# Moving the variance epsilon to VectorE and splitting the last graph's normalisation and store by chunk between VectorE and ScalarE

A Trainium2 kernel in raw Bass, reviewed for correctness before it was run.

## The reference

~~~python
import numpy as np
import jax
import jax.numpy as jnp
def _softmax(x, axis=-1):
    return jax.nn.softmax(x, axis=axis)
def _gelu(x):
    return jax.nn.gelu(x, approximate=True)
def _silu(x):
    return jax.nn.silu(x)
def _sigmoid(x):
    return jax.nn.sigmoid(x)
def _layernorm(x, axis=-1, eps=1e-05):
    m = jnp.mean(x, axis=axis, keepdims=True)
    v = jnp.var(x, axis=axis, keepdims=True)
    return (x - m) / jnp.sqrt(v + eps)
def _scatter_add(tgt, idx, src, axis=0):
    return tgt.at[idx].add(src)
def _segment_sum(src, seg, n):
    return jax.ops.segment_sum(src, seg, n)
kernel_name = 'mk_adj_resnorm_d1_adj_r2_edb0d5'
def setup_inputs(seed: int=0):
    np.random.seed(seed)
    _w = jnp.asarray
    def _rec_inputs():
        import jax
        import jax.numpy as jnp
        _gk = jax.random.key(seed)
        x = -0.0005207 + 1.001 * jax.random.normal(jax.random.fold_in(_gk, 1), (16, 512, 128), jnp.float32)
        _w = (1.0 + jnp.arange(512, dtype=jnp.float32)) ** (-0.5)
        _w = _w / _w.mean()
        _pij = jnp.clip(0.00390625 * _w[:, None] * _w[None, :], 0.0, 1.0)
        _a = jax.random.uniform(jax.random.fold_in(_gk, 2), (16, 512, 512)) < _pij
        _a = jnp.logical_or(_a, jnp.swapaxes(_a, -1, -2))
        _a = jnp.logical_or(_a, jnp.eye(512, dtype=bool))
        _af = _a.astype(jnp.float32)
        _af = _af * jax.random.uniform(jax.random.fold_in(_gk, 3), (16, 512, 512), jnp.float32, 0.05, 1)
        adj = _af
        return (x, adj)
    x, adj = _rec_inputs()
    def _L0_gnn_setup():
        import jax, jax.numpy as jnp
        import numpy as np
        B, N, F = (8, 512, 128)
        OUT, REL = (128, 16)
        NADJ = 7
        key = jax.random.key(seed)
        k0, k1, k2, k3, k4 = jax.random.split(key, 5)
        features = jax.random.normal(k0, (B, N, F), dtype=jnp.float32)
        A1 = jax.random.uniform(k1, (B, N, N), dtype=jnp.float32)
        A2 = jax.random.uniform(k2, (B, N, N), dtype=jnp.float32)
        W = jax.random.normal(k3, (NADJ, F + REL, OUT), dtype=jnp.float32) * 0.05
        W_edges = jnp.ones((NADJ, REL), dtype=jnp.float32)
        b = jax.random.uniform(k4, (N, OUT), dtype=jnp.float32, minval=-0.05, maxval=0.05)
        return {'features': features, 'A1': A1, 'A2': A2, 'W': W, 'W_edges': W_edges, 'b': b}
    _L0_gnn_all = _L0_gnn_setup()
    _L0_gnn_in = {k: v for k, v in _L0_gnn_all.items() if k in ('W', 'W_edges', 'b')}
    del _L0_gnn_all
    return {'x': x, 'adj': adj, 'L0_gnn_W': _L0_gnn_in['W'], 'L0_gnn_W_edges': _L0_gnn_in['W_edges'], 'L0_gnn_b': _L0_gnn_in['b']}
def reference(x, adj, L0_gnn_W, L0_gnn_W_edges, L0_gnn_b):
    import jax
    import jax.numpy as jnp
    def _L0_gnn_ref(features, A1, A2, W, W_edges, b):
        import jax, jax.numpy as jnp
        import numpy as np
        B, N, F = (8, 512, 128)
        OUT, REL = (128, 16)
        NADJ = 7
        eye = jnp.zeros_like(A1) + jnp.eye(N, dtype=A1.dtype)
        shifted = jnp.roll(eye, 1, axis=0)
        A_fwd = [A1, A2, shifted]
        A_list = A_fwd + [jnp.swapaxes(a, 1, 2) for a in A_fwd]
        A_list.append(eye)
        A = jnp.stack(A_list, axis=0)
        HW = jnp.einsum('bnf,rfo->rbno', features, W[:, :F]) + jnp.einsum('rd,rdo->ro', W_edges, W[:, F:])[:, None, None, :]
        AHW = jnp.einsum('rbnm,rbmo->rbno', A, HW)
        out = jnp.max(AHW, axis=0) + b
        return out
    x = _layernorm(x + _L0_gnn_ref(x, adj, adj, L0_gnn_W, L0_gnn_W_edges, L0_gnn_b), axis=-1)
    return x
_drawn_inputs = setup_inputs
def setup_inputs(seed=0):
    import zlib
    import numpy as np
    out = dict(_drawn_inputs(seed))
    spreads = {'L0_gnn_W_edges': (1.0, 0.2)}
    factors = {}
    for name, (base, spread) in spreads.items():
        noise = np.random.default_rng([zlib.crc32(name.encode()), seed]).standard_normal(out[name].shape)
        drawn = base * np.exp(spread * noise) if base else spread * noise
        out[name] = jnp.asarray(drawn.astype(out[name].dtype))
    for name, factor in factors.items():
        out[name] = (out[name] * factor).astype(out[name].dtype)
    return out
~~~

## The kernel before

This version passed the check below.

~~~python
from contextlib import ExitStack
import concourse.bass as bass
from concourse import mybir
F32 = mybir.dt.float32
F32R = mybir.dt.float32r
ACT = mybir.ActivationFunctionType
ALU = mybir.AluOpType
P = 128
ROWS = 24
EPS = 1e-5
X_RELS, Z_RELS, Y_RELS = (2, 5, 6), (3, 4), (0, 1)
RELS = X_RELS + Z_RELS + Y_RELS
OUTER = Y_RELS + Z_RELS
Q = 32
ON_VECTOR, ON_GPSIMD, EXACT = (0, 1), (2, 3), ()
def graph_layer(nc, x, adj, W, W_edges, b, tables_d, out):
    GRAPHS, NODES, FEAT = x.shape
    N_REL, K_ALL, OUT = W.shape
    EDGE = K_ALL - FEAT
    C = NODES // P
    NR = len(RELS)
    assert FEAT == P and OUT == P and NODES == 512 and GRAPHS % 2 == 0
    x_d = x.rearrange("g (q k c) f -> g q c k f", q=4, c=Q)
    adj_d = adj.rearrange("g (q k c) m -> g q c k m", q=4, c=Q)
    out_d = out.rearrange("g (q k c) f -> g q c k f", q=4, c=Q)
    bias_d = b.rearrange("(q k c) o -> q c k o", q=4, c=Q)
    blocks_d = adj.rearrange("g (i r) (q m) -> g q r i m", r=Q, q=4)
    ctx = ExitStack()
    with ctx:
        def sb(name, shape, dt=F32):
            return ctx.enter_context(nc.sbuf_tensor(name, shape, dt))
        def bank(name):
            return ctx.enter_context(nc.psum_tensor(name, [P, 512], F32))
        def sem(name):
            return ctx.enter_context(nc.semaphore(name))
        tables = sb("tables", [P, 3 * P + C + 1])
        ident = tables[:, 0:P]
        side_mask = tables[0:EDGE, P:3 * P].rearrange("p (s n) -> p s n", s=2)
        chunk_mask = tables[:, 3 * P:3 * P + C]
        lo_rows = tables[:, 3 * P + C:3 * P + C + 1]
        w = sb("w", [P, N_REL, OUT])
        w_hi = sb("w_hi", [P, N_REL, OUT], F32R)
        w_lo = sb("w_lo", [P, N_REL, OUT], F32R)
        w_edge = sb("w_edge", [EDGE, N_REL, OUT])
        edges = sb("edges", [EDGE, N_REL])
        edge_lhs = sb("edge_lhs", [EDGE, len(OUTER), P])
        c_hi = sb("c_hi", [P, len(OUTER), OUT], F32R)
        c_rows = sb("c_rows", [P, len(OUTER), OUT], F32R)
        c_col = sb("c_col", [P, len(X_RELS)])
        bias = sb("bias", [P, C, OUT])
        eps = sb("eps", [P, C])
        neg_half = sb("neg_half", [P, C])
        zeros = sb("zeros", [P, 2 * C])
        blocks = [sb(f"blocks{n}", [P, NODES // Q, P]) for n in range(2)]
        at = [sb(f"at{n}", [P, C, NODES]) for n in range(2)]
        a = [sb(f"a{n}", [P, C, NODES]) for n in range(2)]
        a_hi = [sb(f"a_hi{n}", [P, C, NODES], F32R) for n in range(2)]
        a_lo = [sb(f"a_lo{n}", [P, C, NODES], F32R) for n in range(2)]
        at_hi = [sb(f"at_hi{n}", [P, C, NODES], F32R) for n in range(2)]
        at_lo = [sb(f"at_lo{n}", [P, C, NODES], F32R) for n in range(2)]
        xs = [sb(f"xs{n}", [P, C, FEAT]) for n in range(2)]
        x_hi = [sb(f"x_hi{n}", [P, C, FEAT], F32R) for n in range(2)]
        x_lo = [sb(f"x_lo{n}", [P, C, FEAT], F32R) for n in range(2)]
        xt_hi = [sb(f"xt_hi{n}", [P, NODES], F32R) for n in range(2)]
        xt_lo = [sb(f"xt_lo{n}", [P, NODES], F32R) for n in range(2)]
        xb = [sb(f"xb{n}", [P, C, FEAT]) for n in range(2)]
        sums = [sb(f"sums{n}", [P, 2 * C]) for n in range(2)]
        sum_parts = [sb(f"sum_parts{n}", [P, P]) for n in range(2)]
        o = [sb(f"o{n}", [P, C, OUT]) for n in range(2)]
        sums_hi = sb("sums_hi", [P, 2 * C], F32R)
        sum_rows = sb("sum_rows", [P, NODES], F32R)
        zt_hi = sb("zt_hi", [P, NODES], F32R)
        zt_lo = sb("zt_lo", [P, NODES], F32R)
        yt_hi = sb("yt_hi", [P, NODES], F32R)
        yt_lo = sb("yt_lo", [P, NODES], F32R)
        best = sb("best", [P, NODES])
        best_by_chunk = sb("best_by_chunk", [P, NODES])
        t = sb("t", [P, C, OUT])
        stats = sb("stats", [P, C, 6])
        mean_var = sb("mean_var", [P, C, 2])
        var_eps = sb("var_eps", [P, C])
        rstd = sb("rstd", [P, C])
        shift = sb("shift", [P, C])
        z_ps, y_ps = bank("z_ps"), bank("y_ps")
        rel_ps = [bank(f"rel_ps{n}") for n in range(4)]
        xt_ps = bank("xt_ps")
        misc_ps = bank("misc_ps")
        tables_in = sem("tables_in")
        w_in = sem("w_in")
        bias_in = sem("bias_in")
        edges_in = sem("edges_in")
        x_in = [sem("x_in0"), sem("x_in1")]
        a_in = [sem("a_in0"), sem("a_in1")]
        blocks_in = [sem("blocks_in0"), sem("blocks_in1")]
        stored = [sem("stored0"), sem("stored1")]
        w_hi_done = sem("w_hi_done")
        w_lo_done = sem("w_lo_done")
        pads_zero = sem("pads_zero")
        edge_lhs_done = sem("edge_lhs_done")
        c_mm = sem("c_mm")
        c_hi_done = sem("c_hi_done")
        c_done = sem("c_done")
        a_hi_done = sem("a_hi_done")
        a_lo_done = sem("a_lo_done")
        at_tr = sem("at_tr")
        at_hi_done = sem("at_hi_done")
        at_lo_v = sem("at_lo_v")
        at_lo_g = sem("at_lo_g")
        x_hi_done = sem("x_hi_done")
        x_lo_done = sem("x_lo_done")
        xb_done = sem("xb_done")
        xt_tr = sem("xt_tr")
        xt_hi_done = sem("xt_hi_done")
        xt_lo_done = sem("xt_lo_done")
        sums_hi_done = sem("sums_hi_done")
        parts_done = sem("parts_done")
        sums_tr = sem("sums_tr")
        sum_rows_done = sem("sum_rows_done")
        z_mm = sem("z_mm")
        zt_hi_done = sem("zt_hi_done")
        zt_lo_done = sem("zt_lo_done")
        y_mm = sem("y_mm")
        yt_hi_done = sem("yt_hi_done")
        yt_lo_done = sem("yt_lo_done")
        rel_mm = sem("rel_mm")
        first_done = sem("first_done")
        max_done = sem("max_done")
        back_tr = sem("back_tr")
        t_done = sem("t_done")
        stats_done = sem("stats_done")
        mean_done = sem("mean_done")
        var_done = sem("var_done")
        rstd_done = sem("rstd_done")
        shift_done = sem("shift_done")
        o_done = sem("o_done")
        block = ctx.enter_context(nc.Block())
        def after(eng, s, value):
            if not isinstance(value, int) or value > 0:
                eng.wait_ge(s, value)
        def graphs(eng, step):
            step(0, 0, True, False)
            with eng.Fori(0, GRAPHS // 2 - 1) as h:
                step(h, 1, True, True)
                step(h + 1, 0, True, True)
            step(GRAPHS // 2 - 1, 1, False, True)
        def following(half, odd):
            return (half + 1, 0) if odd else (half, 1)
        @block.sync
        def _(sp):
            def four(dst, src, s):
                for q in range(4):
                    sp.dma_start(dst[q * Q:(q + 1) * Q], src[q]).then_inc(s, 16)
            def load(half, odd, graph, graph_2=False):
                after(sp, a_hi_done, C * (graph - 1))
                after(sp, a_lo_done, C * (graph - 2))
                if graph_2:
                    sp.wait_ge(z_mm, 1)
                four(a[odd], adj_d[graph], a_in[odd])
                after(sp, at_tr, C * (graph - 1))
                four(blocks[odd], blocks_d[graph], blocks_in[odd])
                after(sp, x_lo_done, graph - 2)
                after(sp, xt_tr, graph - 1)
                after(sp, xb_done, graph - 1)
                after(sp, y_mm, graph - 1)
                four(xs[odd], x_d[graph], x_in[odd])
            def store(half, odd, graph):
                after(sp, o_done, C * (graph + 1))
                for q in range(4):
                    sp.dma_start(out_d[graph][q], o[odd][q * Q:(q + 1) * Q]).then_inc(stored[odd], 16)
            four(xs[0], x_d[0], x_in[0])
            four(a[0], adj_d[0], a_in[0])
            four(blocks[0], blocks_d[0], blocks_in[0])
            sp.dma_start(w[:], W[:, 0:FEAT, :].rearrange("r f o -> f r o")).then_inc(w_in, 16)
            load(0, 1, 1)
            four(bias, bias_d, bias_in)
            load(1, 0, 2, graph_2=True)
            with sp.Fori(0, GRAPHS // 2 - 2) as h:
                load(h + 1, 1, 2 * h + 3)
                store(h, 0, 2 * h)
                load(h + 2, 0, 2 * h + 4)
                store(h, 1, 2 * h + 1)
            last = GRAPHS // 2 - 1
            load(last, 1, 2 * last + 1)
            for graph in range(2 * last - 2, GRAPHS):
                store(graph // 2, graph % 2, graph)
            for s in stored:
                sp.wait_ge(s, 64 * (GRAPHS // 2))
        @block.scalar
        def _(act):
            def split_a(half, odd, j):
                g = 2 * half + odd
                if j == 0:
                    act.wait_ge(a_in[odd], 64 * (half + 1))
                    after(act, z_mm, g - 1)
                    after(act, parts_done, 2 * (g - 1))
                act.activation(a_hi[odd][:, j, :], a[odd][:, j, :], ACT.Copy,
                               accum_out=sums[odd][:, j:j + 1]).then_inc(a_hi_done, 1)
            def split_at(half, odd, k):
                g = 2 * half + odd
                act.wait_ge(at_tr, C * g + k + 1)
                if k == 0:
                    after(act, y_mm, g - 1)
                    after(act, parts_done, 2 * (g - 1))
                act.activation(at_hi[odd][:, k, :], at[odd][:, k, :], ACT.Copy,
                               accum_out=sums[odd][:, C + k:C + k + 1]).then_inc(at_hi_done, 1)
            def split_xt(half, odd):
                act.wait_ge(xt_tr, 2 * half + odd + 1)
                act.activation(xt_hi[odd][:], xt_ps[:], ACT.Copy).then_inc(xt_hi_done, 1)
            def round_x(half, odd):
                act.wait_ge(x_in[odd], 64 * (half + 1))
                after(act, y_mm, 2 * half + odd - 1)
                act.activation(x_hi[odd][:], xs[odd][:], ACT.Copy).then_inc(x_hi_done, 1)
            def normalize(half, odd):
                g = 2 * half + odd
                act.wait_ge(shift_done, g + 1)
                after(act, stored[odd], 64 * half)
                for j in range(C):
                    act.activation(o[odd][:, j, :], t[:, j, :], ACT.Identity, bias=shift[:, j:j + 1],
                                   scale=rstd[:, j:j + 1]).then_inc(o_done, 1)
            split_xt(0, 0)
            for j in range(C):
                split_a(0, 0, j)
            act.wait_ge(w_in, 16)
            act.activation(w_hi[:], w[:], ACT.Copy).then_inc(w_hi_done, 1)
            for k in range(C):
                split_at(0, 0, k)
            def split_z(g):
                act.wait_ge(z_mm, g + 1)
                act.activation(zt_hi[:], z_ps[:], ACT.Copy).then_inc(zt_hi_done, 1)
            def split_y(g):
                act.wait_ge(y_mm, g + 1)
                act.activation(yt_hi[:], y_ps[:], ACT.Copy).then_inc(yt_hi_done, 1)
            def spread_sums(g):
                act.wait_ge(sums_tr, g + 1)
                after(act, rel_mm, NR * g)
                for k in range(C):
                    act.activation(sum_rows[:].rearrange("p (q k c) -> p k q c", q=4, k=C)[:, k],
                                   misc_ps[:, 0:P].rearrange("p (q c) -> p q c", q=4), ACT.Copy,
                                   scale=chunk_mask[:, k:k + 1]).then_inc(sum_rows_done, 1)
            def start_max(g):
                act.wait_ge(rel_mm, NR * g + 1)
                act.activation(best[:], rel_ps[0][:], ACT.Identity, bias=c_col[:, 0:1]).then_inc(first_done, 1)
            def step(half, odd, early, late):
                g = 2 * half + odd
                nxt = following(half, odd)
                prev = (half, 0) if odd else (half - 1, 1)
                if not late:
                    split_z(g)
                    for k in range(C):
                        split_a(*nxt, k)
                    round_x(*nxt)
                    split_y(g)
                    act.wait_ge(c_done, 2)
                    start_max(g)
                    spread_sums(g)
                    split_at(*nxt, 0)
                    split_at(*nxt, 1)
                    split_xt(*nxt)
                    split_at(*nxt, 2)
                    split_at(*nxt, 3)
                    return
                if early:
                    split_a(*nxt, 0)
                    round_x(*nxt)
                    split_a(*nxt, 1)
                    split_a(*nxt, 2)
                    split_at(*nxt, 0)
                split_z(g)
                if early:
                    split_a(*nxt, 3)
                    split_at(*nxt, 1)
                spread_sums(g)
                split_y(g)
                start_max(g)
                if early:
                    split_at(*nxt, 2)
                if early:
                    split_xt(*nxt)
                    split_at(*nxt, 3)
                normalize(*prev)
            graphs(act, step)
            normalize(GRAPHS // 2 - 1, 1)
        @block.vector
        def _(dve):
            def transpose_a(half, odd, k):
                g = 2 * half + odd
                if k == 0:
                    dve.wait_ge(blocks_in[odd], 64 * (half + 1))
                    after(dve, at_hi_done, C * (g - 1))
                    after(dve, at_lo_g, len(ON_GPSIMD) * (g - 2))
                    after(dve, at_lo_v, len(ON_VECTOR) * (g - 2))
                    after(dve, y_mm, g - 1)
                dve.transpose(at[odd][:, k, :], blocks[odd][:, :, k * Q:(k + 1) * Q]).then_inc(at_tr, 1)
            def split_at(half, odd, k):
                g = 2 * half + odd
                dve.wait_ge(at_hi_done, C * g + k + 1)
                after(dve, y_mm, g - 1)
                dve.tensor_tensor(at_lo[odd][:, k, :], at[odd][:, k, :], at_hi[odd][:, k, :].bitcast(F32),
                                  ALU.subtract).then_inc(at_lo_v, 1)
            def split_xt(half, odd):
                dve.wait_ge(xt_hi_done, 2 * half + odd + 1)
                dve.tensor_tensor(xt_lo[odd][:], xt_ps[:], xt_hi[odd][:].bitcast(F32),
                                  ALU.subtract).then_inc(xt_lo_done, 1)
            for n in range(2):
                dve.memset(sum_parts[n][:], 0.0).then_inc(pads_zero, 1)
            dve.memset(eps[:], EPS).then_inc(pads_zero, 1)
            dve.memset(neg_half[:], -0.5).then_inc(pads_zero, 1)
            dve.memset(zeros[:], 0.0).then_inc(pads_zero, 1)
            dve.wait_ge(tables_in, 16)
            dve.wait_ge(edges_in, 2 * 16)
            for n, r in enumerate(OUTER):
                dve.tensor_scalar(edge_lhs[:, n, :], side_mask[:, 0 if r in Y_RELS else 1, :], edges[:, r:r + 1],
                                  None, ALU.mult).then_inc(edge_lhs_done, 1)
            split_xt(0, 0)
            for k in range(C):
                transpose_a(0, 0, k)
            dve.wait_ge(c_mm, 1)
            dve.tensor_copy(c_hi[:], misc_ps[:]).then_inc(c_hi_done, 1)
            dve.tensor_copy(c_col[:], xt_ps[:, 0:len(X_RELS)]).then_inc(c_done, 1)
            dve.wait_ge(c_hi_done, 1)
            dve.scalar_tensor_tensor(out=c_rows[:], in0=c_hi[:].bitcast(F32), scalar=lo_rows,
                                     in1=misc_ps[:].rearrange("p (r o) -> p r o", o=OUT),
                                     op0=ALU.mult, op1=ALU.add).then_inc(c_done, 1)
            dve.wait_ge(w_hi_done, 1)
            dve.tensor_tensor(w_lo[:], w[:], w_hi[:].bitcast(F32), ALU.subtract).then_inc(w_lo_done, 1)
            def take_max(g, q):
                dve.wait_ge(rel_mm, NR * g + q + 1)
                if q == 1:
                    dve.wait_ge(first_done, g + 1)
                else:
                    dve.wait_ge(max_done, (NR - 1) * g + q - 1)
                ps = rel_ps[q % 4][:]
                if q < len(X_RELS):
                    op = dve.scalar_tensor_tensor(out=best[:], in0=ps, scalar=c_col[:, q:q + 1], in1=best[:],
                                                  op0=ALU.add, op1=ALU.max)
                elif q < NR - 1:
                    op = dve.tensor_tensor(best[:], ps, best[:], ALU.max)
                else:
                    after(dve, back_tr, g)
                    nodes = "p (q k c) -> p q k c"
                    op = dve.tensor_tensor(best_by_chunk[:].rearrange("p (k q c) -> p q k c", k=C, q=4),
                                           ps.rearrange(nodes, q=4, k=C), best[:].rearrange(nodes, q=4, k=C),
                                           ALU.max)
                op.then_inc(max_done, 1)
            def add_residual(g):
                odd = g[1]
                g = 2 * g[0] + g[1]
                dve.wait_ge(back_tr, g + 1)
                dve.wait_ge(xb_done, g + 1)
                after(dve, o_done, C * g)
                dve.tensor_tensor(t[:], misc_ps[:].rearrange("p (j f) -> p j f", j=C), xb[odd][:],
                                  ALU.add).then_inc(t_done, 1)
                dve.wait_ge(t_done, g + 1)
                after(dve, mean_done, C * g)
                for j in range(C):
                    dve.bn_stats(stats[:, j, :], t[:, j, :]).then_inc(stats_done, 1)
            def wait_stats(half, odd):
                g = 2 * half + odd
                dve.wait_ge(stats_done, C * (g + 1))
            def mean_and_variance():
                for j in range(C):
                    dve.bn_aggr(mean_var[:, j, :], stats[:, j, :]).then_inc(mean_done, 1)
            def negative_shift(half, odd):
                g = 2 * half + odd
                dve.wait_ge(rstd_done, g + 1)
                dve.scalar_tensor_tensor(out=shift[:], in0=mean_var[:, :, 0], scalar=-1.0, in1=rstd[:],
                                         op0=ALU.mult, op1=ALU.mult).then_inc(shift_done, 1)
            def split_z(g):
                dve.wait_ge(zt_hi_done, g + 1)
                dve.tensor_tensor(zt_lo[:], z_ps[:], zt_hi[:].bitcast(F32), ALU.subtract).then_inc(zt_lo_done, 1)
            def split_y(g):
                dve.wait_ge(yt_hi_done, g + 1)
                dve.tensor_tensor(yt_lo[:], y_ps[:], yt_hi[:].bitcast(F32), ALU.subtract).then_inc(yt_lo_done, 1)
            def step(half, odd, early, late):
                g = 2 * half + odd
                nxt = following(half, odd)
                prev = (half, 0) if odd else (half - 1, 1)
                if not late:
                    split_z(g)
                    transpose_a(*nxt, 0)
                    transpose_a(*nxt, 1)
                    split_y(g)
                    take_max(g, 1)
                    take_max(g, 2)
                    take_max(g, 3)
                    transpose_a(*nxt, 2)
                    take_max(g, 4)
                    transpose_a(*nxt, 3)
                    take_max(g, 5)
                    take_max(g, 6)
                    for k in ON_VECTOR:
                        split_at(*nxt, k)
                    split_xt(*nxt)
                    return
                if early:
                    transpose_a(*nxt, 0)
                    transpose_a(*nxt, 1)
                add_residual(prev)
                wait_stats(*prev)
                split_z(g)
                mean_and_variance()
                if early:
                    transpose_a(*nxt, 2)
                    transpose_a(*nxt, 3)
                split_y(g)
                take_max(g, 1)
                negative_shift(*prev)
                take_max(g, 2)
                if early:
                    split_xt(*nxt)
                take_max(g, 3)
                take_max(g, 4)
                take_max(g, 5)
                take_max(g, 6)
                if early:
                    for k in ON_VECTOR:
                        split_at(*nxt, k)
            graphs(dve, step)
            add_residual((GRAPHS // 2 - 1, 1))
            wait_stats(GRAPHS // 2 - 1, 1)
            mean_and_variance()
            negative_shift(GRAPHS // 2 - 1, 1)
        @block.gpsimd
        def _(pool):
            def split_a(half, odd, j):
                g = 2 * half + odd
                pool.wait_ge(a_hi_done, C * g + j + 1)
                if j == 0:
                    after(pool, z_mm, g - 1)
                pool.tensor_tensor(a_lo[odd][:, j, :], a[odd][:, j, :], a_hi[odd][:, j, :].bitcast(F32),
                                   ALU.subtract).then_inc(a_lo_done, 1)
            def split_at(half, odd, k):
                g = 2 * half + odd
                pool.wait_ge(at_hi_done, C * g + k + 1)
                after(pool, y_mm, g - 1)
                pool.tensor_tensor(at_lo[odd][:, k, :], at[odd][:, k, :], at_hi[odd][:, k, :].bitcast(F32),
                                   ALU.subtract).then_inc(at_lo_g, 1)
            def split_x(half, odd):
                g = 2 * half + odd
                pool.wait_ge(x_hi_done, g)
                after(pool, y_mm, g - 1)
                pool.tensor_tensor(x_lo[odd][:], xs[odd][:], x_hi[odd][:].bitcast(F32),
                                   ALU.subtract).then_inc(x_lo_done, 1)
            def split_sums(half, odd):
                g = 2 * half + odd
                n = 2 * C
                pool.wait_ge(a_hi_done, C * (g + 1))
                pool.wait_ge(at_hi_done, C * (g + 1))
                after(pool, parts_done, 2 * g)
                after(pool, sums_tr, g - 1)
                pool.tensor_tensor(sums_hi[:], sums[odd][:], zeros[:], ALU.add).then_inc(sums_hi_done, 1)
                pool.wait_ge(sums_hi_done, g + 1)
                parts = sum_parts[odd][:, 0:4 * n].rearrange("p (b a n) -> p b a n", b=2, n=n)
                pool.tensor_tensor(parts[:, 0, 1, :], sums[odd][:], sums_hi[:].bitcast(F32),
                                   ALU.subtract).then_inc(parts_done, 1)
                pool.tensor_copy(parts[:, :, 0, :],
                                 sums_hi[:].bitcast(F32).rearrange("p (a n) -> p a n", a=1).to_broadcast([P, 2, n])
                                 ).then_inc(parts_done, 1)
            def add_bias(half, odd):
                g = 2 * half + odd
                pool.wait_ge(x_in[odd], 64 * (half + 1))
                after(pool, t_done, g - 1)
                pool.tensor_tensor(xb[odd][:], xs[odd][:], bias[:], ALU.add).then_inc(xb_done, 1)
            def inverse_deviation(half, odd):
                g = 2 * half + odd
                pool.wait_ge(mean_done, C * (g + 1))
                pool.tensor_tensor(var_eps[:], mean_var[:, :, 1], eps[:], ALU.add).then_inc(var_done, 1)
                pool.wait_ge(var_done, g + 1)
                after(pool, o_done, C * g)
                pool.tensor_tensor(rstd[:], var_eps[:], neg_half[:], ALU.pow).then_inc(rstd_done, 1)
            pool.dma_start(tables[:], tables_d).then_inc(tables_in, 16)
            with nc.allow_non_contiguous_dma(reason="112 numbers"):
                pool.dma_start(edges[:], W_edges.rearrange("r d -> d r")).then_inc(edges_in, 16)
            pool.dma_start(w_edge[:], W[:, FEAT:K_ALL, :].rearrange("r d o -> d r o")).then_inc(edges_in, 16)
            pool.wait_ge(pads_zero, 5)
            split_sums(0, 0)
            pool.wait_ge(bias_in, 4 * 16)
            add_bias(0, 0)
            def step(half, odd, early, late):
                nxt = following(half, odd)
                prev = (half, 0) if odd else (half - 1, 1)
                if early:
                    if not late:
                        split_a(*nxt, 0)
                    split_x(*nxt)
                    for j in range(0 if late else 1, C - 1):
                        split_a(*nxt, j)
                if late:
                    inverse_deviation(*prev)
                if early:
                    split_a(*nxt, C - 1)
                    for k in ON_GPSIMD:
                        split_at(*nxt, k)
                    split_sums(*nxt)
                    add_bias(*nxt)
            graphs(pool, step)
            inverse_deviation(GRAPHS // 2 - 1, 1)
        @block.tensor
        def _(pe):
            def transpose_x(half, odd):
                g = 2 * half + odd
                pe.wait_ge(x_in[odd], 64 * (half + 1))
                after(pe, xt_lo_done, g)
                for k in range(C):
                    op = pe.transpose(xt_ps[:].rearrange("p (q k c) -> p k q c", q=4, k=C)[:, k], xs[odd][:, k, :],
                                      ident)
                op.then_inc(xt_tr, 1)
            def transpose_back(g):
                pe.wait_ge(max_done, (NR - 1) * (g + 1))
                for j in range(C):
                    op = pe.transpose(misc_ps[:, j * P:(j + 1) * P],
                                      best_by_chunk[:, j * P:(j + 1) * P], ident)
                op.then_inc(back_tr, 1)
            def transpose_sums(half, odd):
                g = 2 * half + odd
                pe.wait_ge(parts_done, 2 * (g + 1))
                after(pe, t_done, g)
                pe.transpose(misc_ps[:, 0:P], sum_parts[odd][:], ident).then_inc(sums_tr, 1)
            def product(ps, w_parts, v_parts, start, stop):
                (wh, wl), (vh, vl) = w_parts, v_parts
                pe.matmul(ps, wh, vh, start=start, stop=False)
                pe.matmul(ps, wh, vl, start=False, stop=False)
                return pe.matmul(ps, wl, vh, start=False, stop=stop)
            def constants():
                pe.wait_ge(edge_lhs_done, len(OUTER))
                for n, r in enumerate(OUTER):
                    pe.matmul(misc_ps[:, n * OUT:(n + 1) * OUT], edge_lhs[:, n, :], w_edge[:, r, :],
                              start=True, stop=True)
                pe.wait_ge(xt_lo_done, 1)
                for n, r in enumerate(X_RELS):
                    op = pe.matmul(xt_ps[:, n:n + 1], w_edge[:, r, :], edges[:, r:r + 1], start=True, stop=True)
                op.then_inc(c_mm, 1)
            pe.wait_ge(tables_in, 16)
            transpose_x(0, 0)
            def step(half, odd, early, late):
                g = 2 * half + odd
                nxt = following(half, odd)
                if late:
                    pe.wait_ge(x_lo_done, g)
                else:
                    pe.wait_ge(a_in[odd], 64)
                after(pe, zt_lo_done, g)
                for j in range(C):
                    first, last = j == 0, j == C - 1
                    if late:
                        pe.wait_ge(a_lo_done, C * (g - 1) + j + 1)
                        op = product(z_ps[:], (x_hi[odd][:, j, :], x_lo[odd][:, j, :]),
                                     (a_hi[odd][:, j, :], a_lo[odd][:, j, :]), first, last)
                    else:
                        op = pe.matmul(z_ps[:], xs[odd][:, j, :], a[odd][:, j, :], start=first, stop=last)
                    if j == C - 1:
                        op.then_inc(z_mm, 1)
                if late:
                    pe.wait_ge(sum_rows_done, C * g)
                    transpose_back(g - 1)
                else:
                    constants()
                after(pe, yt_lo_done, g)
                for k in range(C):
                    first, last = k == 0, k == C - 1
                    if k in EXACT or not late:
                        pe.wait_ge(at_tr, C * g + k + 1)
                        op = pe.matmul(y_ps[:], xs[odd][:, k, :], at[odd][:, k, :], start=first, stop=last)
                    else:
                        if k in ON_VECTOR:
                            pe.wait_ge(at_lo_v, len(ON_VECTOR) * (g - 1) + ON_VECTOR.index(k) + 1)
                        else:
                            pe.wait_ge(at_lo_g, len(ON_GPSIMD) * (g - 1) + ON_GPSIMD.index(k) + 1)
                        op = product(y_ps[:], (x_hi[odd][:, k, :], x_lo[odd][:, k, :]),
                                     (at_hi[odd][:, k, :], at_lo[odd][:, k, :]), first, last)
                    if k == C - 1:
                        op.then_inc(y_mm, 1)
                    if k == 2 and late:
                        transpose_sums(half, odd)
                if not late:
                    pe.wait_ge(w_lo_done, 1)
                for q, r in enumerate(RELS):
                    if q == 0:
                        after(pe, max_done, (NR - 1) * g)
                    elif q == 4:
                        pe.wait_ge(first_done, g + 1)
                    elif q > 4:
                        pe.wait_ge(max_done, (NR - 1) * g + q - 4)
                    if q == 0:
                        pe.wait_ge(xt_lo_done, g + 1)
                    if r in X_RELS:
                        v_parts = (xt_hi[odd][:], xt_lo[odd][:])
                    elif r in Z_RELS:
                        pe.wait_ge(zt_lo_done, g + 1)
                        pe.wait_ge(sum_rows_done, C * (g + 1))
                        v_parts = (zt_hi[:], zt_lo[:])
                    else:
                        pe.wait_ge(yt_lo_done, g + 1)
                        v_parts = (yt_hi[:], yt_lo[:])
                    ps = rel_ps[q % 4][:]
                    op = product(ps, (w_hi[:, r, :], w_lo[:, r, :]), v_parts, True, r in X_RELS)
                    if r in OUTER:
                        op = pe.matmul(ps, c_rows[:, OUTER.index(r), :], sum_rows[:], start=False, stop=True)
                    op.then_inc(rel_mm, 1)
                    if q == 1 and not late:
                        pe.wait_ge(c_done, 2)
                        transpose_sums(half, odd)
                    if early and q == 1:
                        transpose_x(*nxt)
            graphs(pe, step)
            transpose_back(GRAPHS - 1)
def kernel(x, adj, L0_gnn_W, L0_gnn_W_edges, L0_gnn_b):
    import numpy as np
    import concourse.bacc as bacc
    from concourse.bass_utils import run_bass_kernel_spmd
    row = np.arange(P)
    used = row < ROWS
    sides = np.broadcast_to((used & (row // 4 % 2 == np.arange(2)[:, None])).reshape(1, 2 * P), (P, 2 * P))
    chunks = used[:, None] & (row[:, None] % 4 == np.arange(4))
    lo_rows = -1.0 * (used & (row // 8 == 2))[:, None]
    arrays = {
        "x": x, "adj": adj, "w": L0_gnn_W, "w_edges": L0_gnn_W_edges, "b": L0_gnn_b,
        "tables": np.concatenate([np.eye(P), sides, chunks, lo_rows], axis=1, dtype=np.float32),
    }
    arrays = {f"in_{k}_dram": np.ascontiguousarray(v) for k, v in arrays.items()}
    nc = bacc.Bacc("TRN2", target_bir_lowering=False, num_devices=1)
    args = [nc.dram_tensor(k, v.shape, mybir.dt.from_np(v.dtype), kind="ExternalInput").ap()
            for k, v in arrays.items()]
    out = nc.dram_tensor("out_dram", x.shape, F32, kind="ExternalOutput").ap()
    graph_layer(nc, *args, out)
    r = run_bass_kernel_spmd(nc, [arrays], core_ids=[0])
    return r.results[0]["out_dram"]
~~~

## The change

The change shortens the layer-norm tail. The epsilon is now added on VectorE by `add_eps`, after the variance is aggregated, so GpSimd is left with only the power that gives `rstd`, and the `eps` tensor disappears. For the last graph, where nothing follows to hide the normalisation, chunks 0 and 1 are normalised on VectorE and chunks 2 and 3 on ScalarE. Each chunk is stored as soon as it is ready, under `o_last_done` or `o_done`.

~~~diff
--- before.py
+++ after.py
@@ -12,8 +12,9 @@
 RELS = X_RELS + Z_RELS + Y_RELS
 OUTER = Y_RELS + Z_RELS
 Q = 32
 ON_VECTOR, ON_GPSIMD, EXACT = (0, 1), (2, 3), ()
+LAST_ON_VECTOR, LAST_ON_SCALAR = (0, 1), (2, 3)
 def graph_layer(nc, x, adj, W, W_edges, b, tables_d, out):
     GRAPHS, NODES, FEAT = x.shape
     N_REL, K_ALL, OUT = W.shape
     EDGE = K_ALL - FEAT
@@ -47,9 +48,8 @@
         c_hi = sb("c_hi", [P, len(OUTER), OUT], F32R)
         c_rows = sb("c_rows", [P, len(OUTER), OUT], F32R)
         c_col = sb("c_col", [P, len(X_RELS)])
         bias = sb("bias", [P, C, OUT])
-        eps = sb("eps", [P, C])
         neg_half = sb("neg_half", [P, C])
         zeros = sb("zeros", [P, 2 * C])
         blocks = [sb(f"blocks{n}", [P, NODES // Q, P]) for n in range(2)]
         at = [sb(f"at{n}", [P, C, NODES]) for n in range(2)]
@@ -132,8 +132,9 @@
         var_done = sem("var_done")
         rstd_done = sem("rstd_done")
         shift_done = sem("shift_done")
         o_done = sem("o_done")
+        o_last_done = sem("o_last_done")
         block = ctx.enter_context(nc.Block())
         def after(eng, s, value):
             if not isinstance(value, int) or value > 0:
                 eng.wait_ge(s, value)
@@ -180,10 +181,14 @@
                 load(h + 2, 0, 2 * h + 4)
                 store(h, 1, 2 * h + 1)
             last = GRAPHS // 2 - 1
             load(last, 1, 2 * last + 1)
-            for graph in range(2 * last - 2, GRAPHS):
+            for graph in range(2 * last - 2, GRAPHS - 1):
                 store(graph // 2, graph % 2, graph)
+            for done, before, chunks in ((o_last_done, 0, LAST_ON_VECTOR), (o_done, C * (GRAPHS - 1), LAST_ON_SCALAR)):
+                for n, j in enumerate(chunks):
+                    sp.wait_ge(done, before + n + 1)
+                    sp.dma_start(out_d[GRAPHS - 1][:, :, j], o[1][:, j, :]).then_inc(stored[1], 16)
             for s in stored:
                 sp.wait_ge(s, 64 * (GRAPHS // 2))
         @block.scalar
         def _(act):
@@ -209,13 +214,13 @@
             def round_x(half, odd):
                 act.wait_ge(x_in[odd], 64 * (half + 1))
                 after(act, y_mm, 2 * half + odd - 1)
                 act.activation(x_hi[odd][:], xs[odd][:], ACT.Copy).then_inc(x_hi_done, 1)
-            def normalize(half, odd):
+            def normalize(half, odd, chunks=range(C)):
                 g = 2 * half + odd
                 act.wait_ge(shift_done, g + 1)
                 after(act, stored[odd], 64 * half)
-                for j in range(C):
+                for j in chunks:
                     act.activation(o[odd][:, j, :], t[:, j, :], ACT.Identity, bias=shift[:, j:j + 1],
                                    scale=rstd[:, j:j + 1]).then_inc(o_done, 1)
             split_xt(0, 0)
             for j in range(C):
@@ -278,9 +283,9 @@
                     split_xt(*nxt)
                     split_at(*nxt, 3)
                 normalize(*prev)
             graphs(act, step)
-            normalize(GRAPHS // 2 - 1, 1)
+            normalize(GRAPHS // 2 - 1, 1, LAST_ON_SCALAR)
         @block.vector
         def _(dve):
             def transpose_a(half, odd, k):
                 g = 2 * half + odd
@@ -302,9 +307,8 @@
                 dve.tensor_tensor(xt_lo[odd][:], xt_ps[:], xt_hi[odd][:].bitcast(F32),
                                   ALU.subtract).then_inc(xt_lo_done, 1)
             for n in range(2):
                 dve.memset(sum_parts[n][:], 0.0).then_inc(pads_zero, 1)
-            dve.memset(eps[:], EPS).then_inc(pads_zero, 1)
             dve.memset(neg_half[:], -0.5).then_inc(pads_zero, 1)
             dve.memset(zeros[:], 0.0).then_inc(pads_zero, 1)
             dve.wait_ge(tables_in, 16)
             dve.wait_ge(edges_in, 2 * 16)
@@ -359,8 +363,13 @@
                 dve.wait_ge(stats_done, C * (g + 1))
             def mean_and_variance():
                 for j in range(C):
                     dve.bn_aggr(mean_var[:, j, :], stats[:, j, :]).then_inc(mean_done, 1)
+            def add_eps(half, odd):
+                g = 2 * half + odd
+                dve.wait_ge(mean_done, C * (g + 1))
+                after(dve, rstd_done, g)
+                dve.tensor_scalar(var_eps[:], mean_var[:, :, 1], EPS, None, ALU.add).then_inc(var_done, 1)
             def negative_shift(half, odd):
                 g = 2 * half + odd
                 dve.wait_ge(rstd_done, g + 1)
                 dve.scalar_tensor_tensor(out=shift[:], in0=mean_var[:, :, 0], scalar=-1.0, in1=rstd[:],
@@ -400,8 +409,10 @@
                 split_z(g)
                 mean_and_variance()
                 if early:
                     transpose_a(*nxt, 2)
+                add_eps(*prev)
+                if early:
                     transpose_a(*nxt, 3)
                 split_y(g)
                 take_max(g, 1)
                 negative_shift(*prev)
@@ -418,9 +429,14 @@
             graphs(dve, step)
             add_residual((GRAPHS // 2 - 1, 1))
             wait_stats(GRAPHS // 2 - 1, 1)
             mean_and_variance()
+            add_eps(GRAPHS // 2 - 1, 1)
             negative_shift(GRAPHS // 2 - 1, 1)
+            dve.wait_ge(shift_done, GRAPHS)
+            for j in LAST_ON_VECTOR:
+                dve.tensor_scalar(o[1][:, j, :], t[:, j, :], rstd[:, j:j + 1], shift[:, j:j + 1],
+                                  ALU.mult, ALU.add).then_inc(o_last_done, 1)
         @block.gpsimd
         def _(pool):
             def split_a(half, odd, j):
                 g = 2 * half + odd
@@ -462,18 +478,16 @@
                 after(pool, t_done, g - 1)
                 pool.tensor_tensor(xb[odd][:], xs[odd][:], bias[:], ALU.add).then_inc(xb_done, 1)
             def inverse_deviation(half, odd):
                 g = 2 * half + odd
-                pool.wait_ge(mean_done, C * (g + 1))
-                pool.tensor_tensor(var_eps[:], mean_var[:, :, 1], eps[:], ALU.add).then_inc(var_done, 1)
                 pool.wait_ge(var_done, g + 1)
                 after(pool, o_done, C * g)
                 pool.tensor_tensor(rstd[:], var_eps[:], neg_half[:], ALU.pow).then_inc(rstd_done, 1)
             pool.dma_start(tables[:], tables_d).then_inc(tables_in, 16)
             with nc.allow_non_contiguous_dma(reason="112 numbers"):
                 pool.dma_start(edges[:], W_edges.rearrange("r d -> d r")).then_inc(edges_in, 16)
             pool.dma_start(w_edge[:], W[:, FEAT:K_ALL, :].rearrange("r d o -> d r o")).then_inc(edges_in, 16)
-            pool.wait_ge(pads_zero, 5)
+            pool.wait_ge(pads_zero, 4)
             split_sums(0, 0)
             pool.wait_ge(bias_in, 4 * 16)
             add_bias(0, 0)
             def step(half, odd, early, late):
~~~

## The check

The check is the build for the chip, then a run in the instruction-level simulator with its race detector on. The run must end, and the outputs must be finite and agree with the reference within bounds. The ways it can end:

A. it passes
B. a data race: two accesses to the same memory (SBUF, PSUM or DRAM) that nothing orders, a PSUM bank conflict among them
C. a semaphore race: a wait that different increments can meet, or an increment or clear that is not ordered with a wait and can change what the wait sees
D. deadlock or hang: instructions wait on each other for ever, whether the build finds the cycle, the simulator stops, or the run times out
E. NaN or inf turns up in an output or on the way
F. wrong values: finite, but they differ from the reference by more than the check allows
G. a read of memory that was never written or still holds another tile's data, or an access out of bounds
H. the build refuses the kernel: no space, an operand or instruction that the hardware rules do not allow, or a check of the builder such as low-precision accumulation
I. the chip stops the program with an error

## The review, before the run

Numbers used below: GRAPHS = 16, C = 4, and the last graph is g = 15 with half 7, odd 1.

**Epsilon move**
- `pads_zero`: the remaining memsets are two `sum_parts`, `neg_half` and `zeros`. That makes 4, which matches `pool.wait_ge(pads_zero, 4)`. Nothing else reads `eps`.
- `var_eps`: VectorE writes it and GpSimd reads it after `pool.wait_ge(var_done, g + 1)`. Reuse is guarded by `after(dve, rstd_done, g)`, which means the previous power has finished. Safe.
- `mean_var`: `add_eps` waits for its own `mean_done` at C*(g+1). The next `bn_aggr` follows `add_residual`, whose `o_done` wait at C*g implies the earlier normalise. That in turn implies `shift_done`, `rstd_done` and `var_done`. Safe.
- `rstd`: GpSimd keeps `after(pool, o_done, C * g)`. At g = 15 this is 60, and graphs 0 to 14 supply exactly 60.
- Deadlock: `add_eps(prev)` waits only on VectorE's own means and on an `rstd` that the previous `negative_shift` already needed. GpSimd's `inverse_deviation` then waits on a VectorE instruction that does not depend on later GpSimd work. No cycle.

**Tail counts**
- ScalarE adds only two `o_done` increments for graph 15, for a total of 62. SP waits for 61 and 62, and no wait for 64 remains.
- `o_last_done` reaches 2, and SP waits for 1 and 2.
- `stored[1]` gets seven stores of 64 plus four chunk DMAs of 16, which is 512. The final wait is 64*8 = 512.
- `t`, `rstd` and `shift` are ready for the VectorE instructions through `t_done`, `rstd_done` and `dve.wait_ge(shift_done, GRAPHS)`.
- Numerics: t*rstd + shift is the same formula as the activation.

**DMA shape**
`out_d[GRAPHS - 1][:, :, j]` is [4, 32, 128], while `o[1][:, j, :]` is [128, 128]. Element counts and order agree (q, then c, then f), so the values would be right. Every older DMA here has equal shapes on both sides, so a builder check on shapes is a residual risk.

**Reuse of `o[1]`: the least trusted place**
`o[1]` was last filled for graph 13, and SP stores it with four DMAs that increment `stored[1]`. Their completion is visible as `stored[1]` reaching 7*64 = 448.

In the old code ScalarE alone rewrote `o[1]`, behind `after(act, stored[odd], 64 * half)`, which is 448 at half = 7. The new VectorE loop writes `o[1][:, j, :]` for j = 0, 1 behind `shift_done` only.

Indirect ordering does not supply the missing edge:
- `shift_done` 16 is VectorE's own increment.
- Behind it are `rstd_done` 16, `var_done` 16 and `o_done` 60.
- `o_done` 60 covers the normalise of graph 14, which waited for `stored[0]` at 448. It also covers graph 13's normalise, which waited for `stored[1]` at 384 (stores up to graph 11).
- The only wait for 448 on `stored[1]` before the end is ScalarE's own in the last `normalize`. That runs beside the VectorE writes, and VectorE does not wait on it.
- Issue order on SP proves nothing about completion. The Trainium skill's page "DMA: Bandwidth & Descriptors" says that the completion semaphore is the ordering a kernel has.

So graph 13's DMA read of `o[1]` chunks 0 and 1 and the VectorE write of graph 15 are unordered. In time the store has probably finished long before, so values would look right, but a detector that follows ordering edges should report it.

**Secondary effect**
The early chunk stores also increment `stored[1]`, and they can run while ScalarE still waits for 448. Chunk increments could then stand in for missing increments of graph 13. This is a semaphore race from the same missing wait, and it comes later than the VectorE write. A `dve.wait_ge(stored[1], 64 * (GRAPHS // 2 - 1))` before the loop would close both.

Chances: A 0.16, B 0.56, C 0.10, D 0.02, E 0.01, F 0.02, G 0.01, H 0.11, I 0.01.

Forecast: B

## The result

The version failed with a data race.

~~~text
RaceCondition: Single-core race (core 0)
WRITE(o1) without proper synchronization with prior op READ(o1) that updates stored1 to 400, but this WRITE only waited on stored1 >= 384. The prior op is SDMA packets on HWDGE queue of SP (qSPDynamicHW) engines 0,1,2,3,4,5,6,7,8,9,10,11,12,13,14,15 (#249 on engine 0).
Prior Instruction I-315 :  SP DMACopy wait:S[o_done]>=56 out=[dt.float32@out_dram_set+851968:[[128, 32], [4096, 4], [1, 128]]] in=[dt.float32@o1_set:[[512, 32], [128, 4], [1, 128]]] queue=qSPDynamicHW mode=Copy oob_is_err=True cce_op=AluOpType.bypass single_packet=False ant_dge_precooked=True  update:S[stored1]+=16
Current Instruction I-893 : DVE TensorScalarPtr wait:S[shift_done]>=16 out=[dt.float32@o1_set:[[512, 128], [1, 128]]] in=[dt.float32@t_set:[[512, 128], [1, 128]], dt.float32@rstd_set:[[4, 128], [1, 1]], dt.float32@shift_set:[[4, 128], [1, 1]]] op0=AluOpType.mult reverse0=False op1=AluOpType.add reverse1=False apply_transpose=False is_tensor_scalar_addr=False is_scalar_tensor_tensor=False is_tensor_tensor_scan=False negate_second_output=False  update:S[o_last_done]++1
~~~

## The repair

A later version passed the same check. Against the failing version:

~~~diff
--- before.py
+++ after.py
@@ -432,6 +432,7 @@
             mean_and_variance()
             add_eps(GRAPHS // 2 - 1, 1)
             negative_shift(GRAPHS // 2 - 1, 1)
+            dve.wait_ge(stored[1], 64 * (GRAPHS // 2 - 1))
             dve.wait_ge(shift_done, GRAPHS)
             for j in LAST_ON_VECTOR:
                 dve.tensor_scalar(o[1][:, j, :], t[:, j, :], rstd[:, j:j + 1], shift[:, j:j + 1],
~~~

## Why

**The fault.** The change gives half of the last graph's normalisation to VectorE, but not the guard that protected the destination. Each graph's result goes into `o[odd]`, so graphs 13 and 15 share `o[1]`. SP stores graph 13 from that buffer with four DMAs, each with `.then_inc(stored[odd], 16)`. In the version before, only ScalarE refilled the buffer, behind `after(act, stored[odd], 64 * half)`. At half = 7 that is 448, seven stores of 64.

The new loop `for j in LAST_ON_VECTOR: dve.tensor_scalar(o[1][:, j, :], ...)` has directly in front of it only `dve.wait_ge(shift_done, GRAPHS)`. That wait makes `shift` ready and says nothing about whether `o[1]` is free.

**How the message arises.** I-315 waits for `S[o_done]>=56`, which is C * (13 + 1). It writes to output offset 851968 = 13 * 512 * 128. It is therefore graph 13's store, issued by the tail loop over graphs 12, 13 and 14.

The odd graphs 1 to 11 bring `stored[1]` to 6 * 64 = 384. The first of graph 13's four DMAs brings it to 400, the number in the message.

I-893 is the first VectorE write of the new loop, with the wait `S[shift_done]>=16`. Of `stored[1]` it knows only what it inherits. It follows `o_done` increments, and graph 13's ScalarE normalise waited for 64 * 6 = 384 before producing its own. The detector therefore says "only waited on stored1 >= 384". ScalarE's wait for 448 sits in the last `normalize`, on another engine, and VectorE waits for nothing that comes after it.

**The repair.** The one added line, `dve.wait_ge(stored[1], 64 * (GRAPHS // 2 - 1))`, waits for 448 before the first VectorE write. That is the full count for all four DMAs of graph 13; a lower count such as 400 would not have shown that all four had finished.

The count cannot be met by later stores. The only later increments of `stored[1]` are the chunk stores. SP issues the first of them after `o_last_done` reaches 1, and VectorE raises that only after this wait. The line adds the missing order and so cures the fault; it does not merely silence the check.

The same line also closes a second gap. Without it, the two VectorE chunk stores could raise `stored[1]` by 32 while ScalarE still waits for 448, and so stand in for missing increments of graph 13. No run above reported this; it follows from the code alone.

**What has nothing to do with it.** The repair leaves these untouched, and they pass: `add_eps`, the dropped `eps` tensor, `pool.wait_ge(pads_zero, 4)`, the chunk-wise DMAs with their [4, 32, 128] against [128, 128] shapes, and the `o_last_done` and `o_done` counts.

**Not settled.** The failing run stopped at the detector. Whether graph 13's DMA had in fact finished by then, and so whether any value would have been wrong, is not shown.

## On a chip

It could do harm: if graph 13's store were still reading `o[1]` when VectorE writes it, the parts of chunks 0 and 1 of graph 13's output not yet read could receive graph 15's values without an error. By the code, almost a whole graph step lies between that store and the write, so damage would need a strongly delayed DMA, and no chip run is shown. That the completion semaphore is the ordering a kernel has for a DMA rests on the Trainium skill's page "DMA: Bandwidth & Descriptors".

## The review in hindsight

The forecast and the cause were right. The deciding step was to follow `shift_done` 16 back to what it implies about `stored[1]`, instead of stopping at the fact that the inputs are ready. The review found that "graph 13's normalise, which waited for `stored[1]` at 384" is the newest store count VectorE can know, while the buffer needs 448. The tool's message gives the same 384. The wait the review proposed is the line the repair adds.

It also kept apart the likely timing, with the store probably finished, from the missing ordering edge, and so placed the weight on B rather than F. The semaphore race it described as a secondary effect was not reached by any run. The residual doubt about the 3-D against 2-D DMA shapes did not materialise: the simulation got as far as the race, and the repaired version passed with those DMAs unchanged.

## What to carry to other kernels

When part of a loop's work moves to another engine, list every wait the old engine made before its write, including those that free the destination, and give the new engine each one or an ordering that implies it. A wait that makes the inputs ready does not show that an earlier DMA has finished reading the output buffer. For a double-buffered output, work out the store semaphore's count at the trip of reuse and compare it with the highest count the writer can know through its chain of waits; here 448 was needed and 384 was known.
